# A change to a kernel

A Trainium2 kernel in raw Bass. Each change is traced through the code before it is run; then its result is given, and at the end why.

## The kernel

This version passes the check below. Parts that the changes do not touch are left out, as marked.

~~~python
from contextlib import ExitStack
import concourse.bass as bass
from concourse import mybir
ALU = mybir.AluOpType
ACT = mybir.ActivationFunctionType
F32 = mybir.dt.float32
F16 = mybir.dt.float16
I32 = mybir.dt.int32
U32 = mybir.dt.uint32
AX = mybir.AxisListType
RMAX = bass.bass_isa.ReduceOp.max
P = 128
# ... lines 13 to 19 left out
class Steps:
    def __init__(self, eng, sem, call, per, start=0):
        self.eng, self.sem, self.per, self.n = eng, sem, per, 0
        self.base = call * per + start
    def step(self, instruction):
        instruction.then_inc(self.sem, 1)
        self.n += 1
        assert self.n <= self.per
    def wait(self):
        self.eng.wait_ge(self.sem, self.base + self.n)
    def link(self, instruction):
        self.step(instruction)
        self.wait()
# ... lines 33 to 38 left out
def cutter(arena):
    off = [0]
    def take(shape, dtype, at=None):
# ... lines 42 to 44 left out
        words = n * (2 if dtype == F16 else 4) // 4
# ... lines 46 to 58 left out
def attention(nc, ps, arena, cst, x, ctx, w_sim, b_sim, feats, rows, hc_out):
    D = x.shape[1]
    KD = D // P
    NI, J = x.shape[0], ctx.shape[0]
    IB = 256
    NB = NI // IB
    QT = IB // P
    JT = -(-J // P)
    NP = JT // 2
    JR = J - (JT - 1) * P
    AHEAD = 5
    SLOTS = NP + AHEAD
    assert JT == 2 * NP
    take, off = cutter(arena)
    ctxT = take([2, KD, JT * P], F16)
    S = take([SLOTS, 2, IB], F32)
    at = off[0]
    ctxN = take([JT, 2, D], F16)
    raw = take([JT, D], F32, at)
    eT = take([2, 2, KD, IB], F16)
    qT = take([2, KD, IB], F16)
    prob = take([3, 2, 2, IB], F16)
# ... lines 81 to 84 left out
    R = take([IB], F32)
    wrow = take([IB], F32)
    dg = take([2, QT, P], F32)
    xs = take([QT, D], F32)
    eh = take([QT, 2, D], F16)
# ... lines 90 to 93 left out
    ch = take([2, 2, D], F16, at)
    feat = take([2, 2, KD, IB], F16)
    e32 = take([KD, IB], F32)
    w1b = take([D], F32)
# ... lines 98 to 112 left out
    ident, identf, onesf = cst["ident"], cst["identf"], cst["onesf"]
    hc, wtot, cinv_g, cscale_g = hc_out["hc"], hc_out["wtot"], hc_out["ctx_inv"], hc_out["ctx_scale"]
    psS = ps[:, 0:2, :].rearrange("p s (h i) -> p s h i", h=2)
    psA = ps[:, 2:6, 0:IB]
    psT = [ps[:, 2 + h, :].bitcast(F16).rearrange("p (c i) -> p c i", i=P) for h in range(2)]
    psE = ps[:, 6, :].bitcast(F16).rearrange("p (c i) -> p c i", i=P)
    psL = ps[:, 6, 0:IB]
    psC = ps[:, 7, :]
    with ExitStack() as st:
        def sem(name):
            return st.enter_context(nc.semaphore(name))
# ... lines 124 to 132 left out
        x_loaded, ln_step, ln_sd, ln_hi, ln_t, et_ready, et_out, q_step, q_hi = (sem(s) for s in (
            "x_loaded", "ln_step", "ln_sd", "ln_hi", "ln_t", "et_ready", "et_out", "q_step", "q_hi"))
        qk_done, scores_ready, max_done, sub_done, exp_done, hi_done, p_ready, slot_free, av_done = (
            sem(s) for s in ("qk_done", "scores_ready", "max_done", "sub_done", "exp_done",
                             "hi_done", "p_ready", "slot_free", "av_done"))
        merge_done, mT_done, dg_step, mb_done, mb_ready, lsum_done, acc_step = (sem(s) for s in (
            "merge_done", "mT_done", "dg_step", "mb_done", "mb_ready", "lsum_done", "acc_step"))
# ... lines 140 to 144 left out
        LK = 5 * QT + 2
        QK = QT * (KD + 2)
        ACK, HK, EK, DK = KD + 1, 5, 2 * KD, 2 * QT + 2
        @block.sync
        def _(sp):
            def load_x(b):
                sp.dma_start(xs, x[bass.ds(b * IB, IB), :].rearrange("(q p) d -> p q d", p=P))\
                    .then_inc(x_loaded, 16)
            def store_e(b):
                sp.wait_ge(et_ready, QT * b + QT)
# ... lines 155 to 157 left out
                sp.wait_ge(et_out, 16 * b + 16)
            def store_f(c):
                sp.wait_ge(f_lo, KD * c + KD)
                sp.dma_start(feats[bass.ds(c, 1), :, 1:3, :].rearrange("o p f c -> (o p) (f c)"),
                             feat.rearrange("p f s k i -> p (f s k i)")).then_inc(f_out, 16)
# ... lines 163 to 174 stand in the diff
                                .then_inc(const_loaded, 16)
                    sp.dma_start(w1b, w_sim[0:D].partition_broadcast(P)).then_inc(const_loaded, 16)
                    sp.dma_start(bs, b_sim.partition_broadcast(P)).then_inc(const_loaded, 16)
            sp.wait_ge(tail_zero, 1)
            sp.dma_start(raw[0:JR, JT - 1, :], ctx[(JT - 1) * P:J, :]).then_inc(tail_loaded, 16)
# ... lines 180 to 182 left out
            for b in range(2):
                sp.wait_ge(ln_step, LK * (b + 1))
                load_x(b + 1)
                store_e(b)
            with sp.Fori(2, NB - 1) as b:
                sp.wait_ge(ln_step, LK * (b + 1))
                load_x(b + 1)
                store_e(b)
                store_f(b - 2)
            store_f(NB - 3)
            store_e(NB - 1)
            store_f(NB - 2)
            store_f(NB - 1)
            sp.wait_ge(rows_blank, 16)
        @block.gpsimd
        def _(pool):
            pool.memset(raw[:, JT - 1, :], 0.0).then_inc(tail_zero, 1)
            pool.memset(onesf, 1.0).then_inc(made, 1)
# ... lines 201 to 206 left out
            pool.iota(blank[:, D:D + 1].bitcast(U32), pattern=[[0, 1]], base=NI, channel_multiplier=0)\
# ... lines 208 to 216 left out
        def _(dve):
            def norm_stats(b):
                s = Steps(dve, ln_step, b, LK)
# ... lines 220 to 226 left out
            def norm(b):
                s = Steps(dve, ln_step, b, LK)
                s.n = 2 * QT
                dve.wait_ge(ln_sd, b + 1)
                s.link(dve.reciprocal(rs, sd))
                for q in range(QT):
                    s.step(dve.tensor_scalar(xs[:, q, :], xs[:, q, :], mv[:, q, 0:1], rs[:, q:q + 1],
                                             ALU.subtract, ALU.mult))
            def norm_lo(b):
                s = Steps(dve, ln_step, b, LK)
                s.n = 3 * QT + 1
                for q in range(QT):
                    dve.wait_ge(ln_hi, QT * b + q + 1)
                    s.step(dve.tensor_tensor(eh[:, q, 1, :], xs[:, q, :], eh[:, q, 0, :], ALU.subtract))
# ... lines 241 to 246 left out
            def query(b, q):
                s = Steps(dve, q_step, b, QK)
                s.n = q * (KD + 2)
                et = eT[:, bass.ds(b % 2, 1)].rearrange("p o s k i -> p (o s) k i")[:, :, :, q * P:(q + 1) * P]
                dve.wait_ge(et_ready, QT * b + q + 1)
                if q:
                    s.wait()
                s.link(dve.tensor_tensor(es, et[:, 0], et[:, 1], ALU.add))
# ... lines 255 to 260 stand in the diff
            def scale_of(s, sc, p2, m):
                s.link(dve.tensor_scalar(p2.bitcast(I32), m.bitcast(I32), EXPONENT, None, ALU.bitwise_and))
                s.link(dve.tensor_scalar(sc.bitcast(I32), p2.bitcast(I32), -1, float((254 + TOP) << 23),
                                         ALU.mult, ALU.add))
            def running_max(b, t):
                n = b * NP + t
                dve.wait_ge(scores_ready, n + 3)
                if t == 0:
                    dve.tensor_copy(M, slot_of(n)).then_inc(max_done, 1)
                else:
                    dve.wait_ge(max_done, n)
                    dve.tensor_tensor(M, M, slot_of(n), ALU.max).then_inc(max_done, 1)
# ... lines 273 to 291 left out
            def low_and_sum(a, first):
                dve.wait_ge(hi_done, a + 1)
                pr = prob[:, bass.ds(a % 3, 1)].rearrange("p o s h i -> p (o s) h i")
                dve.scalar_tensor_tensor(out=pr[:, 1], in0=slot_of(a), scalar=P_SCALE, in1=pr[:, 0],
                                         op0=ALU.mult, op1=ALU.subtract).then_inc(p_ready, 1)
                if first:
                    dve.tensor_copy(L, slot_of(a)).then_inc(slot_free, 1)
# ... lines 299 to 307 stand in the diff
                                         AX.X, ALU.max))
                s.link(dve.tensor_tensor(m2[:, 1, :], m2[:, 0, :], ew[:, bass.ds(c * QT, QT)], ALU.add))
                for n in range(2):
                    for q in range(QT):
                        s.step(dve.tensor_scalar(dg[:, n, q, :], identf, m2[:, n, q:q + 1], None, ALU.mult))
            def take_acc(c):
                s = Steps(dve, acc_step, c, ACK)
                dve.wait_ge(lsum_done, c + 1)
                s.link(dve.reciprocal(R, psL))
                dve.wait_ge(av_done, NP * (c + 1) + 3)
# ... lines 318 to 334 left out
            def pool_top(c):
                s = Steps(dve, hc_step, c, HK)
# ... lines 337 to 339 left out
            def pool_part(c, k):
                s = Steps(dve, e_step, c, EK)
                s.n = 2 * k
                et = eT[:, bass.ds(c % 2, 1)].rearrange("p o s k i -> p (o s) k i")
                if k:
                    s.wait()
                s.link(dve.tensor_tensor(e32[:, k, :], et[:, 0, k, :], et[:, 1, k, :], ALU.add))
                if k == 0:
                    dve.wait_ge(hc_w, 2 * c + 2)
                s.step(dve.tensor_tensor_reduce(out=Mc, in0=e32[:, k, :], in1=wrow, scale=1.0, scalar=0.0,
                                                op0=ALU.mult, op1=ALU.add, accum_out=hcp[:, k:k + 1]))
            def pool_update(c):
                s = Steps(dve, hc_step, c, HK)
                s.n = 3
                dve.wait_ge(e_step, EK * (c + 1))
                dve.tensor_copy(top, new)
                s.step(dve.scalar_tensor_tensor(out=hc, in0=hc, scalar=rr[:, 0:1], in1=hcp,
                                                op0=ALU.mult, op1=ALU.add))
# ... lines 358 to 371 stand in the diff
                    running_max(b, 1)
                low_and_sum(a0, True)
                pool_top(b - 1)
                if not last:
                    for t in range(2, AHEAD):
                        running_max(b, t)
                for t in range(NP):
                    if t + 1 < NP:
# ... lines 380 to 404 stand in the diff
            dve.memset(wtot, 0.0).then_inc(setup, 1)
            dve.wait_ge(made, 9)
            dve.tensor_copy(ident, identf).then_inc(setup, 1)
            dve.wait_ge(const_loaded, 64)
            dve.tensor_reduce(wmx, wcol, AX.X, ALU.max, apply_absolute_value=True).then_inc(setup, 1)
            norm_stats(0)
            s = Steps(dve, setup, 0, 11)
# ... lines 412 to 419 left out
            norm(0)
            norm_lo(0)
            for g in range(GROUPS):
                dve.wait_ge(ctx_loaded[g], 16)
                dve.tensor_reduce(cmax[:, g * GT:(g + 1) * GT], raw[:, g * GT:(g + 1) * GT, :], AX.X, ALU.max,
                                  apply_absolute_value=True)
# ... lines 426 to 431 stand in the diff
            dve.wait_ge(setup, 12)
            s = Steps(dve, g_step, 0, 7)
            s.step(dve.tensor_reduce(gmax, cmax, AX.X, ALU.max))
            dve.wait_ge(g_all, 1)
# ... lines 436 to 441 left out
            for t in range(NP):
                if t + 1 < NP:
                    split_pair(t + 1)
                if t >= 1:
                    running_max(0, t - 1)
                if t == 1:
                    norm_stats(1)
                if t == 3:
                    norm(1)
                if t == 4:
                    norm_lo(1)
# ... lines 453 to 458 stand in the diff
            iteration(NB - 1, norms=False)
            iteration(NB, last=True, norms=False)
            take_acc(NB - 1)
            for k in range(KD):
                products(NB - 1, k)
                lows(NB - 1, k)
        @block.scalar
        def _(act):
# ... lines 467 to 474 left out
            def turned(t):
                act.wait_ge(ct_done, 2 * t + 3)
                act.copy(ctxT[:, :, :, 2 * t * P:(2 * t + 1) * P],
                         psT[0].rearrange("p (s k) i -> p s k i", s=2)).then_inc(ct_act, 1)
            def norm_sd(b):
                act.wait_ge(ln_step, LK * b + 2 * QT)
                act.activation(sd, mv[:, :, 1], ACT.Sqrt, bias=lneps[:, 0:1], scale=1 / LN_SCALE ** 2)\
                   .then_inc(ln_sd, 1)
            def norm_hi(b):
# ... lines 484 to 497 stand in the diff
                act.wait_ge(q_step, QK * b + (KD + 2) * q + KD + 1)
                act.copy(qT[:, 0, :, q * P:(q + 1) * P], es).then_inc(q_hi, 1)
            def scores(b, t):
                n = b * NP + t
                act.wait_ge(qk_done, n + 1)
                act.wait_ge(slot_free, n + 1)
                slot = S[:, bass.ds(n % SLOTS, 1)].rearrange("p o h i -> p (o h) i")
                bank = psS[:, bass.ds(n % 2, 1)].rearrange("p o h i -> p (o h) i")
                if t < NP - 1:
                    act.activation(slot, bank, ACT.Identity, bias=zero[:, 0:1], scale=sinv[:, 0:1])\
                       .then_inc(scores_ready, 1)
                else:
                    act.activation(slot[:, 0, :], bank[:, 0, :], ACT.Identity, bias=zero[:, 0:1], scale=sinv[:, 0:1])
                    act.activation(slot[:, 1, :], bank[:, 1, :], ACT.Identity, bias=pad[:, 0:1], scale=sinv[:, 0:1])\
                       .then_inc(scores_ready, 1)
# ... lines 513 to 520 left out
            def high_hq(c, k):
                if k == 0:
                    act.wait_ge(acc_step, ACK * (c + 1))
                    act.wait_ge(f_out, 16 * (c + 1))
                act.copy(feat[:, 0, 0, k, :], hq[:, k, :]).then_inc(f_hi, 1)
            def high_eh(c, k):
                act.wait_ge(f_eh, KD * c + k + 1)
# ... lines 528 to 537 stand in the diff
                probabilities(a0 + 1)
                if not last:
                    for t in range(2, AHEAD):
                        scores(b, t)
                act.wait_ge(hc_step, HK * (b - 1) + 3)
                act.activation(rr, top, ACT.Exp, bias=neg[:, 0:1]).then_inc(hc_w, 1)
                act.activation(wrow, Mb[:, 1, :], ACT.Exp, bias=neg[:, 0:1], accum_out=ws).then_inc(hc_w, 1)
# ... lines 545 to 569 stand in the diff
            split_pair(0)
            for t in range(NP):
                if t + 1 < NP:
                    split_pair(t + 1)
                turned(t)
                if t >= 1:
                    scores(0, t - 1)
                if t == 2:
# ... lines 578 to 585 stand in the diff
            iteration(1, first=True)
            with act.Fori(2, NB - 1) as b:
                iteration(b)
            iteration(NB - 1, norms=False)
            iteration(NB, last=True, norms=False)
            for k in range(KD):
                high_hq(NB - 1, k)
# ... lines 593 to 607 stand in the diff
                    if t:
                        pe.wait_ge((ct_act, ct_dve)[h], t)
                    for s in range(2):
                        for k in range(KD):
                            mm = pe.transpose(psT[h][:, s * KD + k, :], ch[:, h, s, k * P:(k + 1) * P], ident)
                    mm.then_inc(ct_done, 1)
            def scores(b, t):
                n = b * NP + t
                pe.wait_ge(scores_ready, n + 1)
                for h in range(2):
                    out = psS[:, bass.ds(n % 2, 1), h, :].rearrange("p o i -> p (o i)")
                    for k in range(KD):
                        for s, r in ((0, 0), (0, 1), (1, 0)):
                            mm = pe.matmul(out, ctxT[:, s, k, (2 * t + h) * P:(2 * t + h + 1) * P], qT[:, r, k, :],
                                           start=(k == 0 and s + r == 0), stop=(k == KD - 1 and s == 1))
                mm.then_inc(qk_done, 1)
            def products(b, t):
                a = (b - 1) * NP + t
                pe.wait_ge(p_ready, a + 1)
                for h in range(2):
                    for k in range(KD):
                        for s, r in ((0, 0), (0, 1), (1, 0)):
                            mm = pe.matmul(
                                psA[:, k, :], ctxN[:, 2 * t + h, s, k * P:(k + 1) * P],
                                prob[:, bass.ds(a % 3, 1), r, h, :].rearrange("p o i -> p (o i)"),
                                start=(t + h + s + r == 0), stop=(t == NP - 1 and h == 1 and s == 1))
                mm.then_inc(av_done, 1)
            def sums(c):
                pe.wait_ge(slot_free, SLOTS + NP * (c + 1))
# ... lines 637 to 656 stand in the diff
                    pe.wait_ge(acc_step, ACK * (b - 1))
                if first:
                    pe.wait_ge(c_kept, JT)
                for t in range(NP):
# ... lines 661 to 672 stand in the diff
                    turn_ctx(t + 1)
                pe.wait_ge(ct_act, t + 1)
                pe.wait_ge(ct_dve, t + 1)
# ... lines 676 to 683 stand in the diff
            iteration(NB - 1, norms=False)
            iteration(NB, last=True, norms=False)
            sums(NB - 1)
def merge_and_route(nc, ps, arena, cst, x, w_qv, b_qv, g_x, g_f, w_r, b_r, feats, rows, x1_out, hc_in):
    D = x.shape[1]
    KD = D // P
    NI = x.shape[0]
    IB = 256
    NB, QT = NI // IB, IB // P
# ... lines 693 to 695 left out
    FT = 3 * KD
# ... lines 697 to 699 left out
    Wt = take([FT, 2, D], F16)
    ft = [take([3, 2, KD, IB], F16) for _ in range(2)]
    W = take([4 * KD, D], F32)
    x2 = [take([QT, D], F32) for _ in range(2)]
    xn = take([QT, D], F32)
    row = [take([QT, ROW], F32) for _ in range(2)]
    halves = [r.bitcast(F16) for r in row]
    xT = take([QT, 2, KD, P], F16)
    bqb, brb = take([D], F32), take([E], F32)
    wr, wrs = take([KD, E], F32), take([KD, 2, E], F16)
# ... lines 710 to 712 left out
    cY, cR, tx, tf, rw = (take([1], F32) for _ in range(5))
# ... lines 714 to 724 left out
    mask = take([QT, E], F16)
    count = take([E], F32)
    base, pos, ohp = take([QT, E], F32), take([QT, E], F32), take([2, QT, E], F32)
    pk, kp, dst, away = (take([2, QT], F32) for _ in range(4))
    dsti = [take([2, QT], U32) for _ in range(2)]
    wk, wsum, wi = take([2, QT], F32), take([QT], F32), take([QT], F32)
    tri, ones = take([P], F16), take([P], F16)
    trif = take([P], F32)
# ... lines 733 to 739 stand in the diff
        def sem(name):
            return st.enter_context(nc.semaphore(name))
        w_loaded, p_loaded, made, mx_done, mx_all, prep, w_hi, w_lo, t_done = (sem(s) for s in (
            "w_loaded", "p_loaded", "made2", "mx_done", "mx_all", "prep", "w_hi", "w_lo", "t_done"))
        f_loaded = [sem("f_loaded_0"), sem("f_loaded_1")]
        x_loaded = [sem("x2_loaded_0"), sem("x2_loaded_1")]
        x_stored = [sem("x1_stored_0"), sem("x1_stored_1")]
        y_done, y_step, sd_done, hi_done, turned, xt_ready, logits, e_done, r_step, counted = (sem(s) for s in (
            "y_done", "y_step", "sd_done", "row_hi", "turned", "xt_ready", "logits", "e_done", "r_step",
# ... lines 749 to 752 left out
        YK = 2 * QT + 2 * QT + 1 + 2 * QT
# ... lines 754 to 756 left out
        def _(sp):
# ... lines 758 to 763 left out
            def load(b, v):
                sp.dma_start(ft[v].rearrange("p f s k i -> p (f s k i)"),
                             feats[bass.ds(b, 1)].rearrange("o p f c -> (o p) (f c)")).then_inc(f_loaded[v], 16)
                sp.dma_start(x2[v], x[bass.ds(b * IB, IB), :].rearrange("(q p) d -> p q d", p=P))\
                    .then_inc(x_loaded[v], 16)
            def store(b, v, n):
                sp.wait_ge(y_step, YK * b + 2 * QT)
                apart(sp, sp_passed)
                sp.dma_start(x1_out[bass.ds(b * IB, IB), :].rearrange("(q p) d -> p q d", p=P), x2[v])\
# ... lines 773 to 777 left out
            with sp.Fori(0, NB // 2 - 1) as n:
                for v in range(2):
                    store(2 * n + v, v, n)
                    sp.wait_ge(y_step, YK * (2 * n + v + 1))
                    apart(sp, sp_passed)
                    sp.wait_ge(y_done, QT * (2 * n + v + 1))
                    load(2 * n + v + 2, v)
            for v in range(2):
                store(NB - 2 + v, v, NB // 2 - 1)
        @block.gpsimd
        def _(pool):
# ... lines 789 to 800 left out
            with pool.Fori(0, NB // 2) as n:
# ... lines 802 to 812 left out
        @block.vector
        def _(dve):
            def y_part(b, v, q):
                s = Steps(dve, y_step, b, YK)
                s.n = 2 * q
                dve.wait_ge(y_done, QT * b + q + 1)
                s.link(dve.tensor_tensor(x2[v][:, q, :], x2[v][:, q, :], bqb, ALU.add))
                s.step(dve.scalar_tensor_tensor(out=x2[v][:, q, :], in0=psY[:, q, :], scalar=cY[:, 0:1],
                                                in1=x2[v][:, q, :], op0=ALU.mult, op1=ALU.add))
            def norm_part(b, v, n):
                s = Steps(dve, y_step, b, YK)
                s.n = 2 * QT
                s.wait()
                for q in range(QT):
                    s.step(dve.bn_stats(stats[:, q, :], x2[v][:, q, :]))
# ... lines 828 to 833 left out
                for q in range(QT):
                    s.step(dve.tensor_scalar(xn[:, q, :], x2[v][:, q, :], mv[:, q, 0:1], rs[:, q:q + 1],
                                             ALU.subtract, ALU.mult))
                for q in range(QT):
                    dve.wait_ge(hi_done, QT * b + q + 1)
                    s.step(dve.tensor_tensor(halves[v][:, q, D:2 * D], xn[:, q, :], halves[v][:, q, 0:D], ALU.subtract))
                assert s.n == YK
            def route_1(c):
                s = Steps(dve, r_step, c, RK)
# ... lines 843 to 864 left out
            def route_2(c, v, n):
                s = Steps(dve, r_step, c, RK)
# ... lines 867 to 888 left out
                info = row[v][:, :, D:D + 4]
# ... lines 890 to 902 left out
            s = Steps(dve, prep, 0, 40)
# ... lines 904 to 930 left out
            s.step(dve.tensor_scalar(cY, up2, tx[:, 0:1], 2.0 ** -TOP, ALU.mult, ALU.mult))
# ... lines 932 to 936 left out
            for v in range(2):
                s.step(dve.memset(row[v][:, :, D:D + 4], 0.0))
            ready = s.n
            s.wait()
            for k in range(FT):
                dve.wait_ge(w_hi, k + 1)
                dve.scalar_tensor_tensor(out=Wt[:, k, 1, :], in0=W[:, k, :], scalar=sc3[:, k // KD:k // KD + 1],
                                         in1=Wt[:, k, 0, :], op0=ALU.mult, op1=ALU.subtract).then_inc(w_lo, 1)
            def body(b, v, n, routed=True):
                dve.wait_ge(x_loaded[v], 16 * (n + 1))
                y_part(b, v, 0)
                if routed:
                    route_1(b - 1)
                y_part(b, v, 1)
                norm_part(b, v, n)
                if routed:
                    route_2(b - 1, 1 - v, n if v else n - 1)
            body(0, 0, 0, routed=False)
            body(1, 1, 0)
            with dve.Fori(1, NB // 2) as n:
                body(2 * n, 0, n)
                body(2 * n + 1, 1, n)
            route_1(NB - 1)
            route_2(NB - 1, 1, NB // 2 - 1)
        @block.scalar
        def _(act):
# ... lines 963 to 965 left out
            for k in range(FT):
                if k == 0:
                    act.wait_ge(prep, 17 + KD)
                act.mul(Wt[:, k, 0, :], W[:, k, :], sc3[:, k // KD:k // KD + 1]).then_inc(w_hi, 1)
            def body(b, v, n, routed=True):
                if routed:
# ... lines 972 to 978 stand in the diff
                act.activation(sd, mv[:, :, 1], ACT.Sqrt, bias=lneps[:, 0:1], scale=1 / LN_SCALE ** 2)\
                   .then_inc(sd_done, 1)
                act.wait_ge(row_free[v], n + 1)
                for q in range(QT):
                    act.wait_ge(y_step, YK * b + 4 * QT + 2 + q)
                    act.copy(halves[v][:, q, 0:D], xn[:, q, :]).then_inc(hi_done, 1)
# ... lines 985 to 991 stand in the diff
            body(0, 0, 0, routed=False)
            body(1, 1, 0)
            with act.Fori(1, NB // 2) as n:
                body(2 * n, 0, n)
                body(2 * n + 1, 1, n)
# ... lines 997 to 1024 stand in the diff
                                           start=(k + s + r == 0), stop=(k == KD - 1 and s == 1))
                mm.then_inc(logits, 1)
            def counts(c):
                pe.wait_ge(r_step, RK * c + R1)
                pe.matmul(psK[:, 0:QT, :], tri, mask, start=True, stop=True)
# ... lines 1030 to 1039 stand in the diff
            body(0, 0, 0, routed=False)
            body(1, 1, 0)
# ... lines 1042 to 1048 stand in the diff
    KD, KF = D // P, F // P
    CAP = rows.shape[0] // E
    ST = CAP // P
    HALF = CAP // 2
    ROW = rows.shape[1]
# ... lines 1054 to 1056 left out
    hT = take([KF, 2, CAP], F16)
    XT = take([2, KD, CAP], F16)
    Xr = take([ST, ROW], F32)
    Xh = Xr.bitcast(F16)
    h32 = [take([CAP], F32) for _ in range(2)]
    w1s = take([2, KD * F], F16)
    raw = take([KD * F], F32)
    w2s = take([2, KF * D], F16)
    b2b = take([D], F32)
    o32 = [take([D], F32) for _ in range(2)]
    oa = [take([D], F32) for _ in range(2)]
# ... lines 1068 to 1073 left out
    ident, identf = cst["ident"], cst["identf"]
    psH = ps[:, 0:4, 0:HALF].rearrange("p (v h) i -> p v h i", h=2)
    psO = ps[:, 4:6, :]
    psX = ps[:, 6, :].bitcast(F16).rearrange("p (c i) -> p c i", i=P)
    psB = ps[:, 7, 0:P]
    with ExitStack() as st:
        def sem(name):
            return st.enter_context(nc.semaphore(name))
# ... lines 1082 to 1084 left out
        x_loaded, x_turned, xt_ready, a_step = (sem(s) for s in ("rows_loaded", "x_turned", "xt3_ready", "a_step"))
# ... lines 1086 to 1092 left out
        def _(sp):
            def load_w(u, e, second):
                for c in range(4):
                    if second:
                        src = w2[bass.ds(e, 1), c * (F // 4):(c + 1) * (F // 4), :]\
                            .rearrange("o (j p) d -> p (o j) d", p=P)
                        dst = raw.rearrange("p (j d) -> p j d", d=D)[:, c * (KF // 4):(c + 1) * (KF // 4), :]
# ... lines 1100 to 1156 left out
        def _(dve):
            def max_part(u, c, second):
                dve.wait_ge(raw_loaded[c], 16 * (u + 1))
                n = KD * F // 4
                s = Steps(dve, mx_step, u, 5)
# ... lines 1162 to 1167 left out
            def scales(u, second):
                s = Steps(dve, s_step, u, SK)
# ... lines 1170 to 1178 left out
                else:
                    s.step(dve.tensor_scalar(s1.bitcast(I32), wp2.bitcast(I32), -1, float((254 + TOP) << 23),
                                             ALU.mult, ALU.add))
                    s.link(dve.scalar_tensor_tensor(out=hb, in0=mw, scalar=float(D), in1=mb, op0=ALU.mult,
# ... lines 1183 to 1194 left out
            def weights_of(e):
                s = Steps(dve, a_step, e, AK)
                info = Xr[:, :, D:D + 4]
# ... lines 1198 to 1203 left out
            def keep_weights(e):
                s = Steps(dve, a_step, e, AK)
# ... lines 1206 to 1260 left out
        def _(act):
# ... lines 1262 to 1267 left out
            def turned(e, t):
                act.wait_ge(x_turned, ST * e + t + 1)
                act.copy(XT[:, :, :, t * P:(t + 1) * P], psX.rearrange("p (s k) i -> p s k i", s=2))\
                   .then_inc(xt_ready, 1)
# ... lines 1272 to 1308 left out
        def _(pe):
            def turn(e, t):
                if t:
                    pe.wait_ge(xt_ready, ST * e + t)
                else:
                    pe.wait_ge(x_loaded, 16 * (e + 1))
                for s in range(2):
                    for k in range(KD):
                        mm = pe.transpose(psX[:, s * KD + k, :], Xh[:, t, s * D + k * P:s * D + (k + 1) * P], ident)
                mm.then_inc(x_turned, 1)
            def layer_1(e):
                pe.wait_ge(xt_ready, ST * (e + 1))
                pe.wait_ge(s_lo, CH * (2 * e + 1))
                for f in range(KF):
# ... lines 1323 to 1325 left out
                    for k in range(KD):
                        for s, r in ((0, 0), (0, 1), (1, 0)):
                            for h in range(2):
                                mm = pe.matmul(psH[:, f % 2, h, :], w1s[:, s, k * F + f * P:k * F + (f + 1) * P],
                                               XT[:, r, k, h * HALF:(h + 1) * HALF],
                                               start=(k + s + r == 0), stop=(k == KD - 1 and s == 1))
                    mm.then_inc(h_done, 1)
            def layer_2(e, more=True):
                pe.wait_ge(s_lo, CH * (2 * e + 2))
                for t in range(ST):
# ... lines 1336 to 1340 left out
                    for f in range(KF):
                        if t == 0:
                            pe.wait_ge(h_lo, e * KF + f + 1)
                        for s, r in ((0, 0), (0, 1), (1, 0)):
                            mm = pe.matmul(psO[:, t % 2, :], hT[:, f, s, t * P:(t + 1) * P],
                                           w2s[:, r, f * D:(f + 1) * D],
                                           start=(f + s + r == 0), stop=(f == KF - 1 and s == 1))
                    mm.then_inc(o_done, 1)
# ... lines 1349 to 1357 left out
def gated_layer(nc, x, ctx, g_x, g_f, w_sim, b_sim, w_qv, b_qv, w_r, b_r, w1, b1, w2, b2, out):
    x, ctx, out = (a.rearrange("o n d -> (o n) d") for a in (x, ctx, out))
    NI, D = x.shape
    E = w_r.shape[1]
    CAP = max(1, int(1.25 * NI / E))
    ROW = D + 4
    with ExitStack() as st:
        def sbuf(name, shape, dtype):
            return st.enter_context(nc.sbuf_tensor(name, shape, dtype))[:]
        arena = sbuf("arena", [P, 52400], F32)
        cst = {"ident": sbuf("ident", [P, P], F16), "identf": sbuf("identf", [P, P], F32),
               "onesf": sbuf("onesf", [P, P], F32)}
        pooled = sbuf("pooled", [P, 8], F32)
        hc = {"hc": pooled[:, 0:4], "wtot": pooled[:, 4:5], "ctx_inv": pooled[:, 5:6], "ctx_scale": pooled[:, 6:7]}
        ps = st.enter_context(nc.psum_tensor("ps", [P, 8, 512], F32))
        feats = nc.dram_tensor("feats", [NI // 256, P, 3, 2048], F16, kind="Internal").ap()
        rows = nc.dram_tensor("rows", [E * CAP, ROW], F32, kind="Internal").ap()
        attention(nc, ps, arena, cst, x, ctx, w_sim, b_sim, feats, rows, hc)
        merge_and_route(nc, ps, arena, cst, x, w_qv, b_qv, g_x, g_f, w_r, b_r, feats, rows, out, hc)
        experts(nc, ps, arena, cst, w1, b1, w2, b2, rows, out)
# ... lines 1378 to 1393 left out
~~~

## The check

Each version is built for the chip and then run in the instruction-level simulator with its race detector on. The run must end, and the outputs must be finite and agree with the reference within bounds. A version can fail by a data race, a semaphore race, a deadlock, NaN or inf, wrong values, a read of memory that it has not written, or a refusal by the build. The simulator fills memory that was never written with NaN and refuses most reads of bytes that still belong to an earlier tile. The race detector takes semaphore waits and drains, with what follows from them, as order. Queue order serves between TensorE's matmuls and transposes, except in the row-tile case below; on another engine it does not order a compute instruction's write after an earlier compute instruction's read, whatever the distance. It also counts as data races, when nothing orders them, two engines on one PSUM bank and 32-partition quadrant, reads included; two matmuls from different row tiles of one tiling mode into one bank and quadrant; and two Pool instructions in which different Q7 cores both read or both write the same 16 partitions, the cores being counted from each operand's start partition. A wait on an engine's compute instruction covers its earlier compute instructions. Most reads of SBUF or PSUM bytes last written under another tensor's name are refused, padding included.

## Change 1, to the kernel above

~~~diff
--- before.py
+++ after.py
@@ -163,12 +163,12 @@
                 sp.wait_ge(f_out, 16 * c + 32)
                 apart(sp, sp_passed)
             sp.sem_inc(f_out, 16)
+            load_x(0)
             for g in range(GROUPS):
                 sp.dma_start(raw[:, g * GT:(g + 1) * GT, :],
                              ctx[g * GT * P:(g + 1) * GT * P, :].rearrange("(j p) d -> p j d", p=P))\
                     .then_inc(ctx_loaded[g], 16)
                 if g == 0:
-                    load_x(0)
                     with nc.allow_non_contiguous_dma("two columns of w_sim, once"):
                         for n in (1, 2):
                             sp.dma_start(wcol[:, n - 1, :], w_sim[n * D:(n + 1) * D].rearrange("(k p) -> p k", p=P))\
@@ -255,6 +255,9 @@
                 for k in range(KD):
                     s.step(dve.tensor_scalar(es[:, k, :], es[:, k, :], wq[:, 1, k:k + 1], wq[:, 0, k:k + 1],
                                              ALU.mult, ALU.add))
+            def query_lo(b, q):
+                s = Steps(dve, q_step, b, QK)
+                s.n = q * (KD + 2) + KD + 1
                 dve.wait_ge(q_hi, QT * b + q + 1)
                 s.step(dve.tensor_tensor(qT[:, 1, :, q * P:(q + 1) * P], es, qT[:, 0, :, q * P:(q + 1) * P],
                                          ALU.subtract))
@@ -299,9 +302,10 @@
                 else:
                     dve.wait_ge(slot_free, SLOTS + a)
                     dve.tensor_tensor(L, L, slot_of(a), ALU.add).then_inc(slot_free, 1)
-            def maxima(c):
+            def merge_maxima(c):
                 dve.wait_ge(max_done, NP * (c + 1))
                 dve.tensor_tensor(Mc, M[:, 0, :], M[:, 1, :], ALU.max).then_inc(merge_done, 1)
+            def maxima(c):
                 dve.wait_ge(mT_done, c + 1)
                 s = Steps(dve, dg_step, c, DK)
                 s.link(dve.tensor_reduce(m2[:, 0, :], psC[:, 0:IB].rearrange("p (q i) -> p q i", q=QT),
@@ -358,14 +362,16 @@
                 s.link(dve.scalar_tensor_tensor(out=wtot, in0=wtot, scalar=rr[:, 0:1], in1=ws,
                                                 op0=ALU.mult, op1=ALU.add))
             def iteration(b, first=False, last=False, norms=True):
-                maxima(b - 1)
-                if not first:
+                if first:
+                    merge_maxima(0)
+                    maxima(0)
+                else:
                     take_acc(b - 2)
-                if not last:
-                    running_max(b, 0)
                 dve.wait_ge(mb_ready, b)
                 a0 = NP * (b - 1)
                 subtract(a0)
+                if not last:
+                    running_max(b, 0)
                 subtract(a0 + 1)
                 subtract(a0 + 2)
                 if not last:
@@ -380,25 +386,33 @@
                         low_and_sum(a0 + t + 1, False)
                     if t + 3 < NP:
                         subtract(a0 + t + 3)
-                    if not last and t + AHEAD < NP:
-                        running_max(b, t + AHEAD)
                     if not first and t < KD:
                         products(b - 2, t)
                     if not first and 1 <= t <= KD:
                         lows(b - 2, t - 1)
-                    if KD <= t < 2 * KD:
-                        pool_part(b - 1, t - KD)
-                    if t == 2 * KD:
+                    if 1 <= t <= KD:
+                        pool_part(b - 1, t - 1)
+                    if t == KD + 1:
                         pool_update(b - 1)
                     if norms:
-                        if t == 1:
+                        if t == 0:
                             norm_stats(b + 1)
+                        if t == 2:
+                            norm(b + 1)
                         if t == 4:
-                            norm(b + 1)
-                        if t == 5:
                             norm_lo(b + 1)
-                        if 11 <= t < 11 + QT:
-                            query(b + 1, t - 11)
+                    if not last:
+                        if t == 8:
+                            merge_maxima(b)
+                        if t == 10:
+                            maxima(b)
+                    if norms:
+                        if t in (8, 11):
+                            query(b + 1, (t - 8) // 3)
+                        if t in (10, 12):
+                            query_lo(b + 1, (t - 10) // 2)
+                    if not last and t + AHEAD < NP:
+                        running_max(b, t + AHEAD)
             dve.sem_inc(slot_free, SLOTS)
             dve.memset(top, NEVER).then_inc(setup, 1)
             dve.memset(hc, 0.0).then_inc(setup, 1)
@@ -426,6 +440,7 @@
                 if g == 0:
                     for q in range(QT):
                         query(0, q)
+                        query_lo(0, q)
             dve.wait_ge(tail_loaded, 16)
             dve.tensor_reduce(cmax[:, JT - 1:JT], raw[:, JT - 1, :], AX.X, ALU.max,
                               apply_absolute_value=True).then_inc(setup, 1)
@@ -453,6 +468,7 @@
             running_max(0, NP - 1)
             for q in range(QT):
                 query(1, q)
+                query_lo(1, q)
             iteration(1, first=True)
             with dve.Fori(2, NB - 1) as b:
                 iteration(b)
@@ -484,14 +500,13 @@
                 for q in range(QT):
                     act.wait_ge(ln_step, LK * b + 2 * QT + 2 + q)
                     act.copy(eh[:, q, 0, :], xs[:, q, :]).then_inc(ln_hi, 1)
-            def norm_turned(b, old):
-                if old:
+            def norm_turned(b, q, old):
+                if old and q == 0:
                     act.wait_ge(et_out, 16 * (b - 1))
                     act.wait_ge(e_step, EK * (b - 1))
                 et = eT[:, bass.ds(b % 2, 1)].rearrange("p o s k i -> p (o s k) i")
-                for q in range(QT):
-                    act.wait_ge(ln_t, QT * b + q + 1)
-                    act.copy(et[:, :, q * P:(q + 1) * P], psE).then_inc(et_ready, 1)
+                act.wait_ge(ln_t, QT * b + q + 1)
+                act.copy(et[:, :, q * P:(q + 1) * P], psE).then_inc(et_ready, 1)
             def query_hi(b, q, old):
                 if old and q == 0:
                     act.wait_ge(qk_done, NP * b)
@@ -528,10 +543,12 @@
                 act.copy(feat[:, 1, 0, k, :], ehs[:, k % 2, :]).then_inc(f_hi, 1)
             def iteration(b, first=False, last=False, norms=True):
                 a0 = NP * (b - 1)
-                if not last:
+                if first:
                     scores(b, 0)
                 act.wait_ge(mb_done, b)
                 act.copy(Mb, psC.rearrange("p (n i) -> p n i", n=2)).then_inc(mb_ready, 1)
+                if not first and not last:
+                    scores(b, 0)
                 probabilities(a0)
                 if not last:
                     scores(b, 1)
@@ -545,25 +562,26 @@
                 for t in range(NP):
                     if t + 2 < NP:
                         probabilities(a0 + t + 2)
-                    if not last and t + AHEAD < NP:
-                        scores(b, t + AHEAD)
                     if not first and t < KD:
                         high_hq(b - 2, t)
                         high_eh(b - 2, t)
                     if norms:
-                        if t == 2:
+                        if t == 1:
                             norm_sd(b + 1)
-                        if t == 4:
+                        if t == 3:
                             norm_hi(b + 1)
-                        if t == 9:
-                            norm_turned(b + 1, True)
-                        if 11 <= t < 11 + QT:
-                            query_hi(b + 1, t - 11, True)
+                        if t in (6, 10):
+                            norm_turned(b + 1, (t - 6) // 4, True)
+                        if t in (9, 12):
+                            query_hi(b + 1, (t - 9) // 3, True)
+                    if not last and t + AHEAD < NP:
+                        scores(b, t + AHEAD)
             act.sem_inc(scores_ready, 2)
             act.wait_ge(made, 9)
             norm_sd(0)
             norm_hi(0)
-            norm_turned(0, False)
+            for q in range(QT):
+                norm_turned(0, q, False)
             for q in range(QT):
                 query_hi(0, q, False)
             act.wait_ge(g_step, 7)
@@ -578,8 +596,8 @@
                     norm_sd(1)
                 if t == 4:
                     norm_hi(1)
-                if t == 6:
-                    norm_turned(1, False)
+                if t in (6, 7):
+                    norm_turned(1, t - 6, False)
             scores(0, NP - 1)
             for q in range(QT):
                 query_hi(1, q, True)
@@ -593,15 +611,14 @@
                 high_eh(NB - 1, k)
         @block.tensor
         def _(pe):
-            def turn_e(b):
-                for q in range(QT):
-                    pe.wait_ge(ln_step, LK * b + 3 * QT + 2 + q)
-                    if q:
-                        pe.wait_ge(et_ready, QT * b + q)
-                    for s in range(2):
-                        for k in range(KD):
-                            mm = pe.transpose(psE[:, s * KD + k, :], eh[:, q, s, k * P:(k + 1) * P], ident)
-                    mm.then_inc(ln_t, 1)
+            def turn_e(b, q):
+                pe.wait_ge(ln_step, LK * b + 3 * QT + 2 + q)
+                if q:
+                    pe.wait_ge(et_ready, QT * b + q)
+                for s in range(2):
+                    for k in range(KD):
+                        mm = pe.transpose(psE[:, s * KD + k, :], eh[:, q, s, k * P:(k + 1) * P], ident)
+                mm.then_inc(ln_t, 1)
             def turn_ctx(t):
                 for h in range(2):
                     pe.wait_ge(c_lo, 2 * t + h + 1)
@@ -637,20 +654,25 @@
                 for h in range(2):
                     mm = pe.matmul(psL, onesf, L[:, h, :], start=(h == 0), stop=(h == 1))
                 mm.then_inc(lsum_done, 1)
-            def iteration(b, first=False, last=False, norms=True):
-                pe.wait_ge(merge_done, b)
+            def turn_maxima(c):
+                pe.wait_ge(merge_done, c + 1)
                 for q in range(QT):
                     mm = pe.transpose(psC[:, q * P:(q + 1) * P], Mc[:, q * P:(q + 1) * P], identf)
                 mm.then_inc(mT_done, 1)
+            def spread_maxima(c):
+                pe.wait_ge(dg_step, DK * (c + 1))
+                pe.matmul(psC, onesf, dg.rearrange("p n q i -> p (n q i)"), start=True, stop=True)\
+                  .then_inc(mb_done, 1)
+            def iteration(b, first=False, last=False, norms=True):
+                if first:
+                    turn_maxima(0)
+                else:
+                    sums(b - 2)
                 if not last:
                     pe.wait_ge(q_step, QK * (b + 1))
                     scores(b, 0)
-                pe.wait_ge(dg_step, DK * b)
-                pe.matmul(psC, onesf, dg.rearrange("p n q i -> p (n q i)"), start=True, stop=True)\
-                  .then_inc(mb_done, 1)
-                if not first:
-                    sums(b - 2)
-                if not last:
+                    if first:
+                        spread_maxima(0)
                     for t in range(1, AHEAD):
                         scores(b, t)
                 if not first:
@@ -661,12 +683,18 @@
                     products(b, t)
                     if not last and t + AHEAD < NP:
                         scores(b, t + AHEAD)
-                    if norms and t == 8:
-                        turn_e(b + 1)
+                    if norms and t in (5, 7):
+                        turn_e(b + 1, (t - 5) // 2)
+                    if not last:
+                        if t == 9:
+                            turn_maxima(b)
+                        if t == 12:
+                            spread_maxima(b)
             pe.sem_inc(av_done, 3)
             pe.sem_inc(ct_done, 2)
             pe.wait_ge(setup, 4)
-            turn_e(0)
+            for q in range(QT):
+                turn_e(0, q)
             turn_ctx(0)
             for t in range(NP):
                 if t + 1 < NP:
@@ -676,8 +704,8 @@
                 if t == 0:
                     pe.wait_ge(q_step, QK)
                 scores(0, t)
-                if t == 5:
-                    turn_e(1)
+                if t in (5, 6):
+                    turn_e(1, t - 5)
             iteration(1, first=True)
             with pe.Fori(2, NB - 1) as b:
                 iteration(b)
@@ -733,7 +761,7 @@
     ident = cst["ident"]
     hc, wtot, cinv, cscale = hc_in["hc"], hc_in["wtot"], hc_in["ctx_inv"], hc_in["ctx_scale"]
     psY = ps[:, 0:2, :]
-    psR = ps[:, 2, :].bitcast(F16).rearrange("p (c i) -> p c i", i=P)
+    psR = [ps[:, n, :].bitcast(F16).rearrange("p (c i) -> p c i", i=P) for n in (2, 5)]
     psG = ps[:, 3, 0:QT * E].rearrange("p (i e) -> p i e", e=E)
     psK = ps[:, 4, 0:2 * QT * E].rearrange("p (n e) -> p n e", e=E)
     with ExitStack() as st:
@@ -972,7 +1000,7 @@
                     c = b - 1
                     for q in range(QT):
                         act.wait_ge(turned, QT * c + q + 1)
-                        act.copy(xT[:, q].rearrange("p s k i -> p (s k) i"), psR).then_inc(xt_ready, 1)
+                        act.copy(xT[:, q].rearrange("p s k i -> p (s k) i"), psR[q]).then_inc(xt_ready, 1)
                     act.wait_ge(r_step, RK * c + 3)
                     act.activation(ex, lg, ACT.Exp).then_inc(e_done, 1)
                 act.wait_ge(y_step, YK * b + 4 * QT)
@@ -985,7 +1013,7 @@
             def tail(c):
                 for q in range(QT):
                     act.wait_ge(turned, QT * c + q + 1)
-                    act.copy(xT[:, q].rearrange("p s k i -> p (s k) i"), psR).then_inc(xt_ready, 1)
+                    act.copy(xT[:, q].rearrange("p s k i -> p (s k) i"), psR[q]).then_inc(xt_ready, 1)
                 act.wait_ge(r_step, RK * c + 3)
                 act.activation(ex, lg, ACT.Exp).then_inc(e_done, 1)
             act.wait_ge(made, 5)
@@ -997,28 +1025,28 @@
             tail(NB - 1)
         @block.tensor
         def _(pe):
-            def merge(b, v, q, first=False):
-                if not first:
+            def merge(b, v, q, part, first=False):
+                if not first and part == 0:
                     pe.wait_ge(y_step, YK * (b - 1) + 2 * q + 2)
-                for k in range(FT):
+                for k in range(part * FT // 2, (part + 1) * FT // 2):
                     if first:
                         pe.wait_ge(w_lo, k + 1)
                     for s, r in ((0, 0), (0, 1), (1, 0)):
                         mm = pe.matmul(psY[:, q, :], ft[v][:, k // KD, s, k % KD, q * P:(q + 1) * P], Wt[:, k, r, :],
                                        start=(k + s + r == 0), stop=(k == FT - 1 and s == 1))
-                mm.then_inc(y_done, 1)
-            def router(c, v):
-                for q in range(QT):
-                    pe.wait_ge(y_step, YK * c + 4 * QT + 2 + QT + q + 1 - 1)
-                    if q:
-                        pe.wait_ge(xt_ready, QT * c + q)
+                if part == 1:
+                    mm.then_inc(y_done, 1)
+            def turn_rows(c, v):
+                for q in range(QT):
+                    pe.wait_ge(y_step, YK * c + 5 * QT + 2 + q)
                     for s in range(2):
                         for k in range(KD):
-                            mm = pe.transpose(psR[:, s * KD + k, :], halves[v][:, q, s * D + k * P:s * D + (k + 1) * P],
-                                              ident)
+                            mm = pe.transpose(psR[q][:, s * KD + k, :],
+                                              halves[v][:, q, s * D + k * P:s * D + (k + 1) * P], ident)
                     mm.then_inc(turned, 1)
-                for q in range(QT):
-                    pe.wait_ge(xt_ready, QT * c + q + 1)
+            def router(c):
+                pe.wait_ge(xt_ready, QT * (c + 1))
+                for q in range(QT):
                     for k in range(KD):
                         for s, r in ((0, 0), (0, 1), (1, 0)):
                             mm = pe.matmul(psG[:, q, :], xT[:, q, s, k, :], wrs[:, k, r, :],
@@ -1030,10 +1058,14 @@
                 pe.matmul(psK[:, QT:2 * QT, :], ones, mask, start=True, stop=True).then_inc(counted, 1)
             def body(b, v, n, routed=True):
                 pe.wait_ge(f_loaded[v], 16 * (n + 1))
-                merge(b, v, 0, first=not routed)
+                merge(b, v, 0, 0, first=not routed)
+                merge(b, v, 0, 1, first=not routed)
                 if routed:
-                    router(b - 1, 1 - v)
-                merge(b, v, 1, first=not routed)
+                    turn_rows(b - 1, 1 - v)
+                merge(b, v, 1, 0, first=not routed)
+                if routed:
+                    router(b - 1)
+                merge(b, v, 1, 1, first=not routed)
                 if routed:
                     counts(b - 1)
             pe.wait_ge(prep, 24 + KD)
@@ -1042,7 +1074,8 @@
             with pe.Fori(1, NB // 2) as n:
                 body(2 * n, 0, n)
                 body(2 * n + 1, 1, n)
-            router(NB - 1, 1)
+            turn_rows(NB - 1, 1)
+            router(NB - 1)
             counts(NB - 1)
 def experts(nc, ps, arena, cst, w1, b1, w2, b2, rows, out):
     E, D, F = w1.shape
~~~

### Trace

1. The hunks, in order.
   - SP: `load_x(0)` moves ahead of the ctx loads (`xs`, `x_loaded`).
   - DVE: `query_lo` is split from `query` (`es`, `qT`, `q_step`, `q_hi`), and `merge_maxima` from `maxima` (`M`, `Mc`, `psC`, `dg`, `merge_done`, `mT_done`, `dg_step`).
   - DVE `iteration`: `merge_maxima(b)` goes to t=8, `maxima(b)` to t=10, `pool_part` to t=1..KD, `query` to t=8 and 11, `query_lo` to t=10 and 12.
   - DVE setup: a `query_lo` call follows each `query` call.
   - ACT: `norm_turned` takes one q (t=6, 10), `query_hi` goes to t=9, 12, and `scores(b, 0)` moves after the `Mb` copy (`psE`, `eT`, `et_ready`, `psC`, `Mb`).
   - PE: `turn_e` takes one q (t=5, 7), `turn_maxima` goes to t=9, `spread_maxima` to t=12, and `sums(b - 2)` to the head of the iteration (`psL`, `psE`, `psC`).
   - Second phase: `psR` becomes banks 2 and 5, `merge` is halved, and `router` is split into `turn_rows` and `router`.

2. Sizes. `hc` is four columns wide and a feats row is 2048 = 2·KD·IB, which gives KD = 4. QT = 2. J is not printed. The old `11 <= t < 11 + QT` and the new `t == 12` both need NP ≥ 13. `merge_maxima(b)` at t=8 needs running maxima 0..NP-1. The prefix issues 0..4 and trips 0..7 issue 5..12, so 13 are done when NP = 13, and a larger NP would block DVE on itself. NP = 13 fits every index and is used below.

3. Does `maxima(b)` at t=10 let `Mb` be overwritten too early? The chain is `dg_step`, then `spread_maxima`, `mb_done`, and the ACT copy into `Mb`. The last `subtract` reading `Mb` is a0+12, issued at t=9 (`t + 3 < NP`). It precedes the `dg` writes, and a wait on a DVE compute instruction covers its earlier compute instructions. Closed.

4. Is `psC` (bank 7) safe? `turn_maxima(b)` waits for `merge_done` b+1. DVE issues that after `dve.wait_ge(mb_ready, b)`, so the ACT copy of the previous spread is complete. `spread_maxima(b)` waits for `dg_step`, after the DVE reduce of `psC`. `dg` is rewritten only after `mb_ready`. `Mc` is rewritten by `pool_part` only after `maxima` waited for `mT_done`, and `M` restarts after that same wait. Closed.

5. Counts of `mb_done`. `spread_maxima(0)` gives 1 for iteration 1. Iteration b gives b+1, and iteration NB-1 gives NB for the last. No deficit.

6. Is there a cycle of waits in a middle trip?
   - DVE t=4 `norm_lo` feeds PE t=5 `turn_e(.,0)`, then ACT t=6, then DVE t=8 `query`.
   - ACT t=9 `query_hi` feeds DVE t=10 `query_lo`. ACT needs `probabilities(a0+11)` first, whose `subtract` is at DVE t=8.
   - PE t=9 needs `p_ready` for a0+9, made by DVE at t=8, and then serves `maxima` at DVE t=10.
   - PE t=7 `turn_e(.,1)` feeds ACT t=10 and DVE t=11.
   - ACT `scores(b, t+5)` needs 13(b-1)+t+1 slots freed, and DVE frees that one at its trip t-1.

   All edges point forward.

7. `q_step` numbering. `query(b, 0)` ends at count 5 and `query_lo` makes 6. `query(b, 1)` starts at n=6 and waits for it. The order 8, 10, 11, 12 keeps this, and `es` is rewritten only after `query_lo` has waited for `q_hi`. Closed.

8. Bank 6 has two users: `psE = ps[:, 6, :]...` (the whole 2 KiB) and `psL = ps[:, 6, 0:IB]`. What orders PE's `sums` write of `psL` after ACT's last read of `psE`? Formerly iteration b ran `pe.wait_ge(q_step, QK * (b + 1))` before `sums(b - 2)`. Those query steps follow `dve.wait_ge(et_ready, QT * b + q + 1)`, so the ACT copies were covered. Now `sums(b - 2)` is issued before that wait.

9. Trip by trip. In iteration 1, PE at t=7 runs `turn_e(2, 1)` into `psE`. ACT at t=10 issues `probabilities(a0 + 12)` first and then `norm_turned(2, 1, True)`, whose `act.copy(et[...], psE)` reads bank 6 and raises `et_ready`. In iteration 2, PE begins with `sums(0)`, whose printed wait is `pe.wait_ge(slot_free, SLOTS + NP * (c + 1))`, that is 18+13 = 31.

10. Does `slot_free` = 31 carry the ACT copy? The 31st increment comes from `low_and_sum(a0 + 12)` at DVE t=11, the first call of that trip. It waits for `hi_done` of a0+12, raised by `probabilities(a0 + 12)`, which stands before the `psE` copy on ACT. That does not cover the copy.

11. Could an earlier DVE wait carry it? Before t=11, DVE has taken `et_ready` only for q=0 (`query` at t=8) and `q_hi` for q=0 (t=10, from ACT t=9). The `et_ready` wait for q=1 is in `query(b+1, 1)`, later in trip t=11 than `low_and_sum`. `mT_done` at t=10 comes from PE. No path there.

12. Could PE's own waits carry it? After `turn_e(2, 1)`, PE waits for `p_ready` up to a0+12 (the same `low_and_sum`), `merge_done`, `dg_step` from DVE t=10, and, at t=7, `scores_ready` for `scores(1, 12)`, which comes from ACT trip 5. The `et_ready` wait inside `turn_e` is for q=0 only. Nothing waits for the q=1 copy. `sums(0)` may therefore write bank 6 on all four quadrants while ACT still reads the same bytes. The Trainium skill's PSUM page says that a TensorE write and a ScalarE read of one bank and quadrant at once collide, and that the hardware does not arbitrate.

13. Remaining places. `turn_rows` keeps its count, since 4·QT+2+QT+q equals 5·QT+2+q. ACT drains both `psR` banks before `router` passes `xt_ready`, so the next transposes are ordered. Split merges keep one `start` and one `stop` per bank, with other groups in other banks. The lines ordering the phases around bank 5 are left out. `load_x(0)` writes only `xs` with its own semaphore.

14. Weighing: the new schedule's counts close and no cycle appears. The fault is in bank 6. `sums(b - 2)` has lost the `q_step` wait that ordered it after the second `psE` copy, first in iteration 2 and in every following iteration whose predecessor has `norms`. It is a missing order on every schedule, so the race detector should report it before any value is compared. The forecast is a data race on PSUM between TensorE and ScalarE.

Verdict before the run: it fails with a data race (chance of passing: 5 in 100).

### Result

The version failed with a data race.

~~~text
PsumBankConflict: PSUM bank conflict (core 0): PE WRITE(ps) and the earlier Activation READ(ps) both use PSUM bank 6, partitions 0-31, and nothing orders them: the earlier instruction is Activation instruction #116 and engine PE is only synchronized with Activation instructions through #115.
Prior Instruction I-2279 : ACT TensorCopy wait:S[ln_t]>=6 out=[dt.float16@arena_set+71808:[[104800, 128], [256, 8], [1, 128]]] in=[dt.float16@ps_set+6144:[[8192, 128], [1, 1024]]]  update:S[et_ready]++1
Current Instruction I-4622 :  PE Matmult wait:S[slot_free]>=R[PE_tmp_4619] out=[dt.float32@ps_set+3072:[[4096, 128], [1, 256]]] in=[dt.float32@arena_set+41728:[[52400, 128], [1, 256]], dt.float32@onesf_set:[[128, 128], [1, 128]]] start_tensor_calc=True stop_tensor_calc=False tile_size=(128, 128) tile_position=(0, 0) 
~~~

## Trying a fix

Steps 8 to 12 found this: bank 6 is psL for the PE Matmult and psE for ACT #116, whose ln_t>=6 is block 2, q=1. A repair can make PE take that copy's et_ready before sums(b - 2); waiting there keeps sums at the head.

~~~diff
--- before.py
+++ after.py
@@ -668,4 +668,6 @@
                     turn_maxima(0)
                 else:
+                    if not last:
+                        pe.wait_ge(et_ready, QT * b + QT)
                     sums(b - 2)
                 if not last:
~~~

Block b's two turns run in iteration b-1, so et_ready reaches QT * b + QT at ACT trip 10 without anything from PE's iteration b. The next increments follow transposes issued after the wait, so its count is unambiguous. The last iteration has no block NB to turn and would deadlock on that count, hence the guard; iteration NB-1 has already taken the final copy. The remaining risk is a second fault in the left-out lines or the second phase, which seems smaller. Chance of passing: 84 in 100.

The patched version passed the check.

The pass confirms that PE's wait for the second `psE` copy cures the race; the patched version was not run on a chip. `sums(b - 2)` stays at the head, so no part of the change is lost, only its overlap with that copy. By reading alone, the wait could also stand at the end of PE's preceding iteration, under `norms`; that form was not run. The other hunks were tested only together.

## Why change 1 failed

The rule is in the message and the PSUM page of the Trainium skill: two engines on one bank and quadrant need an order, and the hardware does not arbitrate. Before the change, `pe.wait_ge(q_step, QK * (b + 1))` stood ahead of `sums` and gave it, through the query's wait for `et_ready`. On a chip a collision raises an error and can leave wrong data; whether the two accesses would overlap in time was not tried.

The trace in hindsight. Steps 8 to 11 decided it, and the patched version's pass bears them out.

Step 12 has one false placing: "After `turn_e(2, 1)`, PE waits for ... at t=7, `scores_ready` for `scores(1, 12)`". In trip 7 `scores` stands before `turn_e`. The source, ACT trip 5, is right (n=25, wait 26, two initial increments, so it is met by ACT's `scores(1, 10)`), and the conclusion stands.

Step 3 relies on the body of `subtract`, and step 10 on that of `probabilities`, both left out; the #115 in the message supports step 10. KD = 4 is consistent with the output of the copy in the message, which writes 2·KD = 8 blocks of 128. The trace named no second fault, and the passing run showed none.

To carry over. When an instruction is moved ahead of a semaphore wait, list every buffer or PSUM bank which that wait also protected for it, including aliases such as `psE` and `psL`, and check that the remaining waits, with what follows from them, reach the last conflicting access, down to the single instruction.
